# A change to a kernel

A Trainium2 kernel in Tile. Each change is traced through the code before it is run; then its result is given, and at the end why.

## The inputs

The reference program's inputs, by name, type and shape:

~~~text
x: float32 [1, 128, 256]
ctx_768: float32 [1, 12544, 192]
L0_xattn_Wq: float32 [256, 256]
L0_xattn_bq: float32 [256]
L0_xattn_Wk: float32 [192, 256]
L0_xattn_bk: float32 [256]
L0_xattn_Wv: float32 [192, 256]
L0_xattn_bv: float32 [256]
L0_xattn_W1: float32 [256, 512]
L0_xattn_b1: float32 [512]
L0_xattn_W2: float32 [512, 256]
L0_xattn_b2: float32 [256]
L0_attn_c_attn_w: float32 [256, 768]
L0_attn_c_attn_b: float32 [768]
L0_attn_c_proj_w: float32 [256, 256]
L0_attn_c_proj_b: float32 [256]
L0_ffn_Wg: float32 [256, 8]
L0_ffn_bg: float32 [8]
L0_ffn_W1: float32 [8, 256, 1024]
L0_ffn_b1: float32 [8, 1024]
L0_ffn_W2: float32 [8, 1024, 256]
L0_ffn_b2: float32 [8, 256]
L1_xattn_Wq: float32 [256, 1024]
L1_xattn_Wk: float32 [192, 1024]
L1_xattn_Wv: float32 [192, 1024]
L1_xattn_Wo: float32 [1024, 256]
L1_xattn_bo: float32 [256]
L1_attn_W: float32 [256, 256]
L1_ffn_router_kernel_DE: float32 [256, 8]
L1_ffn_kernel_gating_EDF: float32 [8, 256, 512]
L1_ffn_kernel_up_EDF: float32 [8, 256, 512]
L1_ffn_kernel_down_EFD: float32 [8, 512, 256]
~~~

## The kernel

This version passes the check below. Parts that the changes do not touch are left out, as marked.

~~~python
from contextlib import ExitStack, contextmanager
import concourse.bass as bass
import concourse.tile as tile
from concourse import mybir
from concourse.masks import make_identity
from concourse._compat import with_exitstack
F32 = mybir.dt.float32
AF = mybir.ActivationFunctionType
ALU = mybir.AluOpType
AX = mybir.AxisListType
P = 128
D = 256
C = 192
SK = 12544
NH = 16
NE = 8
KB = 512
SB = 1024
# ... lines 19 to 25 left out
def perceiver(ctx: ExitStack, tc: tile.TileContext, a: dict, out: bass.AP):
    nc = tc.nc
    const = ctx.enter_context(tc.tile_pool(name="const", bufs=1))
    ring = ctx.enter_context(tc.tile_pool(name="ring", bufs=RING))
    xp = ctx.enter_context(tc.tile_pool(name="xp", bufs=2))
    small = ctx.enter_context(tc.tile_pool(name="small", bufs=4))
    banks = {}
    @contextmanager
    def psum_pool(name, w):
        with tc.tile_pool(name=name, bufs=2, space=bass.MemoryType.PSUM) as pool:
            banks["pool"], banks["w"] = pool, w
            yield pool
    def ps_s(name):
        return banks["pool"].tile([P, 2, KB], F32, tag="s", name=name)
    def ps_w(name):
        return banks["pool"].tile([P, KB], F32, tag="w", name=name, bufs=banks["w"])
    def slot(name):
        return ring.tile([P, 2 * KB], F32, tag="p", name=name)
    def slot_weight(name, ap):
        k, n = ap.shape
# ... lines 46 to 48 left out
    ps_wide, ps_t, ps_mm = ps_s, ps_w, ps_w
    def weight(pool, name, ap, tag=None):
        k, n = ap.shape
# ... lines 52 to 54 left out
    def context_weight(pool, name, ap):
        n = ap.shape[1]
        lo = pool.tile([P, n], F32, tag=name + "_lo", name=name + "_lo")
        hi = pool.tile([P, n], F32, tag=name + "_hi", name=name + "_hi")
        nc.sync.dma_start(lo, ap[0:P, :])
        nc.sync.dma_start(hi[0:64, :], ap[P:C, :])
        nc.sync.dma_start(hi[64:P, :], ap[P:C, :])
        return lo, hi
# ... lines 63 to 77 left out
    for u in range(2):
        nc.vector.tensor_reduce(
            parity[:, u : u + 1], headmask.rearrange("p (i u) -> p u i", u=2)[:, u, :], AX.X, ALU.add
# ... lines 81 to 94 left out
    def add_row(ps, off, n, start=False, rows=rows):
        nc.tensor.matmul(ps, ones[0:1, :], rows[0:1, off : off + n], start=start, stop=True)
# ... lines 97 to 99 left out
    def layernorm(x, name, bank=None):
# ... lines 101 to 106 left out
        if bank is None:
            table(AF.Exp, name + "_table")
# ... lines 109 to 112 left out
        return xn, transposed(xp, xn, 2, name + "T", tag="xnT", bank=bank)
    def transposed(pool, t, n, name, tag, bank=None, **kw):
        tT = pool.tile([P, n, P], F32, tag=tag, name=name, **kw)
        for g in range(0, n, 4):
            m = min(4, n - g)
            pt = ps_t(f"{name}_ps{g}") if bank is None else bank
# ... lines 119 to 122 left out
    def residual(x, ps, name):
        y = xp.tile([P, D], F32, tag="x", name=name)
        nc.vector.tensor_tensor(y, ps, x, ALU.add)
        return y
    def normalised(pool, acc, hd, name):
# ... lines 128 to 130 left out
        nc.vector.tensor_tensor(
            o, acc[:, :, 0:hd], rden.unsqueeze(2).to_broadcast([P, NH, hd]), ALU.mult
        )
        return o.rearrange("p h d -> p (h d)")
    NS = (SK + SB - 1) // SB
    def load_context(pool, name, s, bufs, queue=None, place=None):
        k0 = s * SB
        n = min(SB, SK - k0)
        h = n // 2
        if place is None:
            lo = pool.tile([P, SB], F32, tag="ctx_lo", name=name + "_lo", bufs=bufs)
            hi = pool.tile([P, SB // 2], F32, tag="ctx_hi", name=name + "_hi", bufs=bufs)
        else:
            lo, hi = place(name + "_lo"), place(name + "_hi")
        queue = queue or nc.sync
        queue.dma_start(lo[:, :n], a["ctxT"][0:P, k0 : k0 + n])
        for r in range(2):
            queue.dma_start(
# ... lines 149 to 166 stand in the diff
        def tiled():
            for kc in range(h // P):
                ks = slice(kc * P, (kc + 1) * P)
# ... lines 170 to 183 stand in the diff
        m = src.shape[1]
        for i in range(m):
            nc.tensor.transpose(pt[:, i * P : (i + 1) * P], src[:, i, :], ident)
        return pt[:, : m * P].rearrange("p (m q) -> p m q", q=P)
    def spread_column(dst, col):
        nc.tensor.transpose(dst, col.to_broadcast([P, P]), ident)
    def evacuated(i, dst, src):
        if i:
            nc.scalar.copy(dst, src)
        else:
            nc.vector.tensor_copy(dst, src)
    def router(logits, name, then=None):
        nmax = small.tile([P, 1], F32, tag="r_nmax", name=name + "_nmax")
        nc.vector.tensor_reduce(nmax, logits, AX.X, ALU.max, negate=True)
        pr = small.tile([P, NE], F32, tag="r_e", name=name + "_e")
        nc.scalar.activation(pr, logits, AF.Exp, bias=nmax)
        tot = small.tile([P, 1], F32, tag="r_tot", name=name + "_tot")
        nc.vector.tensor_reduce(tot, pr, AX.X, ALU.add)
        rtot = small.tile([P, 1], F32, tag="r_rtot", name=name + "_rtot")
        nc.vector.reciprocal(rtot, tot)
        if then is not None:
# ... lines 205 to 208 left out
        for i in range(2):
            m = small.tile([P, 1], F32, tag=f"r_m{i}", name=f"{name}_m{i}")
            nc.vector.tensor_reduce(m, prob, AX.X, ALU.max)
            at = small.tile([P, NE], F32, tag=f"r_at{i}", name=f"{name}_at{i}")
            nc.vector.scalar_tensor_tensor(at, prob, m, rank, ALU.is_equal, ALU.mult)
            first = small.tile([P, 1], F32, tag=f"r_first{i}", name=f"{name}_first{i}")
            nc.vector.tensor_reduce(first, at, AX.X, ALU.max)
            oh = small.tile([P, NE], F32, tag=f"r_oh{i}", name=f"{name}_oh{i}")
            nc.vector.tensor_scalar(oh, at, first, None, ALU.is_equal)
            best.append((m, oh))
            if i == 0:
                rest = small.tile([P, NE], F32, tag="r_rest", name=name + "_rest")
                nc.vector.scalar_tensor_tensor(rest, oh, -2.0, prob, ALU.mult, ALU.add)
                prob = rest
        return best
    def combined(best, ws, scale, name):
# ... lines 225 to 227 left out
        nc.vector.scalar_tensor_tensor(w2, best[1][1], ws[1], w, ALU.mult, ALU.add)
# ... lines 229 to 231 left out
    with tc.tile_pool(name="l0w", bufs=1) as lw:
# ... lines 233 to 238 left out
        with tc.tile_pool(name="l0x", bufs=1) as work, ExitStack() as ps0:
            pp = ps0.enter_context(psum_pool("ps0", 2))
            AHEAD, LAG = 4, 13
            NV = 5
            sbs = [(j, s) for j in range(2) for s in range(NS)]
            groups = [(m, g) for m, (j, s) in enumerate(sbs) for g in range(min(SB, SK - s * SB) // 256)]
            per_octet = len(groups) // 2
            first = [t % per_octet % 10 == 0 for t in range(len(groups))]
            last = [t + 1 == len(groups) or first[t + 1] for t in range(len(groups))]
            range_of, start_of = [], []
            for t in range(len(groups)):
                if first[t]:
                    start_of.append(t)
                range_of.append(len(start_of) - 1)
            last_of = [t for t in range(len(groups)) if last[t]]
            kTs, ps, mx, spreads, kept, os, deferred = {}, {}, {}, {}, {}, {}, {}
# ... lines 255 to 265 left out
            def queries(j, xnT, pq):
# ... lines 267 to 271 left out
                nc.vector.tensor_scalar(
                    qT, pq[:, :P], cols[:, COL_BQ + j : COL_BQ + j + 1], 0.25, ALU.add, ALU.mult
# ... lines 274 to 276 left out
            def bank_m(name):
                return pp.tile([P, KB], F32, tag="m", name=name, bufs=1)
            def bank_o(name):
                return pp.tile([P, KB], F32, tag="o", name=name, bufs=1)
# ... lines 281 to 284 left out
            def pieces(t):
# ... lines 286 to 289 left out
                if g == 0:
                    ctxs[m] = load_context(work, f"x0_ctx{m}", s, 2, None if m else nc.scalar)
                    kTs[m] = work.tile([P, SB], F32, tag="kT", name=f"x0_kT{m}", bufs=3)
                lo, hi, h = ctxs[m]
# ... lines 294 to 296 left out
                filling = t < LAG - 1 + AHEAD
                def keys_out(r, src):
                    dst = kTs[m][:, r * h : (r + 1) * h]
                    if filling:
                        nc.scalar.activation(dst, src[:, :h], AF.Identity, bias=bias)
                    else:
                        nc.vector.tensor_scalar(dst, src[:, :h], bias, None, ALU.add)
# ... lines 304 to 307 left out
                def first_half(kind, make, w, evacuate):
                    bank = spare if kind == "v" and m < 2 else None
                    unit = make(f"x0_{kind}{m}", w, ctxs[m], j, bank)
                    tiled, whole, out = work_of[kind]
                    tiled.append(unit[1])
                    whole.append(lambda: unit[2](0))
                    out.append(lambda: evacuate(0, unit[0][0]))
                    deferred[m, kind] = lambda: unit[2](1), lambda: evacuate(1, unit[0][1])
                def second_half(kind):
                    for part, f in zip(work_of[kind][1:], deferred.pop((m, kind))):
                        part.append(f)
                short = s == NS - 1
                if g == 0:
                    first_half("k", project_keys, xwk, keys_out)
                if g == 1 or short:
                    second_half("k")
                if g == 2 or short:
                    first_half("v", project_values, xwv, values_out)
# ... lines 326 to 328 left out
            def scores(t):
                m, g = groups[t]
                st = [ps_s(f"x0_s{t}_{k}") for k in range(2)]
                for c in range(2):
                    ks = slice((2 * g + c) * P, (2 * g + c + 1) * P)
                    for i in range(4):
                        rs = slice(32 * i, 32 * i + 32)
                        nc.tensor.matmul(
                            st[i // 2][:, i % 2, 256 * c : 256 * c + 256], kTs[m][rs, ks],
                            qz[rs, sbs[m][0]].rearrange("p u q -> p (u q)"), start=True, stop=True,
                        )
                return st
            def keep(t, st):
                b = range_of[t]
                ps[t] = [slot(f"x0_p{t}_{k}") for k in range(2)]
                if t == start_of[b] + 1:
                    mx[b] = work.tile([P, 2, 2, KB], F32, tag="mx", name=f"x0_mx{b}")
                for k in range(2):
                    nc.scalar.copy(ps[t][k], st[k].rearrange("p a n -> p (a n)"))
                    if first[t]:
                        continue
                    m = mx[b][:, 1 - k]
                    old = ps[t - 1][1 - k].rearrange("p (a n) -> p a n", a=2) if t == start_of[b] + 1 else m
                    if b:
                        nc.vector.tensor_tensor(m, st[1 - k], old, ALU.max)
                if b == 0 and not first[t]:
                    for k in range(2):
                        m = mx[b][:, k]
                        new, old = (ps[i][k].rearrange("p (a n) -> p a n", a=2) for i in (t, t - 1))
                        nc.vector.tensor_tensor(m, new, old if t == 1 else m, ALU.max)
            def fold(b):
                spreads[b] = work.tile([P, 4, 256], F32, tag="spread", name=f"x0_spread{b}", bufs=2)
                for k in (1, 0):
                    dst, m = spreads[b][:, 2 * k : 2 * k + 2], mx[b][:, k].rearrange("p a (c n) -> p a c n", c=2)
                    if last_of[b] - start_of[b] < 9:
                        nc.vector.tensor_reduce(dst, m.rearrange("p a c n -> p a n c"), AX.X, ALU.max)
                    else:
                        nc.vector.tensor_tensor(dst, m[:, :, 0], m[:, :, 1], ALU.max)
            def range_maximum(b):
                for k in (1, 0):
                    free = last_of[b] + 1 - LAG + 2 >= start_of[b] - 1
# ... lines 370 to 395 left out
            def shift(engine, t, k, banks, by):
                if banks.stop > banks.start:
                    v = ps[t][k].rearrange("p (a c n) -> p a c n", a=2, c=2)[:, banks]
                    n = banks.stop - banks.start
                    engine.tensor_tensor(v, v, by[:, banks].unsqueeze(2).to_broadcast([P, n, 2, 256]), ALU.add)
# ... lines 401 to 406 left out
            def exponent(t, k):
                nc.scalar.activation(ps[t][k], ps[t][k], AF.Exp)
            def attend(t):
                m, g = groups[t]
                b = range_of[t]
                if first[t]:
                    os[b] = bank_o(f"x0_o{b}")
                p = ps.pop(t)
                v = vs[m % NV]
                for c in range(2):
                    for u in range(2):
                        for i in range(4):
                            n0 = KB * (i % 2) + 256 * c + P * u
                            nc.tensor.matmul(
                                os[b][32 * i : 32 * i + 32, u * P : (u + 1) * P],
                                v[:, 2 * g + c, 17 * (2 * i + u) : 17 * (2 * i + u) + 32],
                                p[i // 2][:, n0 : n0 + P],
                                start=(first[t] and c == 0 and u == 0), stop=(last[t] and c == 1),
                                skip_group_check=True,
                            )
# ... lines 427 to 452 left out
            with tc.manual_schedule():
                tiled, whole, k_out = pieces(0)
# ... lines 455 to 457 left out
                _, xnT = layernorm(x, "ln0", early[:, 0])
# ... lines 459 to 462 left out
                for t in range(len(groups) + LAG + 1):
# ... lines 464 to 469 left out
                    spread = range_spread(b) if b is not None else None
# ... lines 471 to 485 left out
                    ahead = [f for n in behind(t) for f in pieces(n)]
# ... lines 487 to 512 left out
            with tc.manual_schedule():
                xw1 = slot_weight("xw1", a["L0_xattn_W1"])
                xw2 = slot_weight("xw2", a["L0_xattn_W2"])
                pb = ps_mm("bvb_ps")
# ... lines 517 to 521 left out
                firstk, pairs = {}, {}
                def load_pair(n):
                    hi = slot(f"k0_hi{n}")
                    for s in range(n, min(n + 2, NS)):
                        k0, h = s * SB, min(SB, SK - s * SB) // 2
                        lo = slot(f"k0_lo{s}")
# ... lines 528 to 534 left out
                def first_keys():
                    for s in range(NS):
                        h = pairs[s][2]
                        pk, tiled, whole = project_keys(f"k0_{s}", kw, pairs[s], 0)
# ... lines 539 to 592 left out
                _, xnT = layernorm(x, "ln1")
        def expert_weights(e):
            return (
                [slot_weight(f"f0_w1_{e}_{c}", a["L0_ffn_W1"][e, c * P : (c + 1) * P]) for c in range(2)],
                [slot_weight(f"f0_w2_{e}_{c}", a["L0_ffn_W2"][e, c * 512 : (c + 1) * 512]) for c in range(2)],
            )
        experts = {}
        with tc.tile_pool(name="l0a", bufs=1) as work, tc.manual_schedule():
# ... lines 601 to 605 left out
            for j in (0, 2, 1, 3):
# ... lines 607 to 612 left out
                if j < 2:
                    qT = work.tile([P, P], F32, tag="qT", name=f"a0_qT{j}", bufs=2)
                    nc.vector.tensor_scalar(qT, pq[:, :P], b, 0.25, ALU.add, ALU.mult)
# ... lines 616 to 619 left out
            pv = ps_mm("a0_pv")
            for c in range(2):
                nc.tensor.matmul(pv[:, :D], xnT[:, c, :], caw[c][:, 0, 2 * D : 3 * D], start=(c == 0), stop=False)
            add_row(pv[:, :D], ROW_AV, D)
# ... lines 624 to 628 left out
            for g in range(2):
                for u in range(2):
                    for i in range(4):
                        rs = slice(32 * i, 32 * i + 32)
                        nc.tensor.matmul(
                            st[i // 2][:, i % 2, 2 * g + u, :], qz[rs, g, u, :], kT[rs, g, :], start=True, stop=True
                        )
            ps = []
            fill(1)
            for k in range(2):
                sm = work.tile([P, 8, P], F32, tag="sm", name=f"a0_sm{k}", bufs=2)
                nc.vector.tensor_tensor(
                    sm, st[k].rearrange("p a b n -> p (a b) n"), causal.unsqueeze(1).to_broadcast([P, 8, P]), ALU.add
# ... lines 642 to 644 left out
                p = work.tile([P, 8, P], F32, tag="ap", name=f"a0_p{k}", bufs=2)
                for e in range(8):
                    nc.scalar.activation(p[:, e], sm[:, e], AF.Exp, bias=nmax[:, e : e + 1])
                ps.append(p)
# ... lines 649 to 651 left out
            nc.vector.tensor_copy(v[:, :, 0:16], pv[:, :D].rearrange("p (h d) -> p h d", d=16))
            fill(4)
            load_pair(8)
            for g in range(2):
                pT = transposed(
                    work, ps[g].rearrange("p e n -> p (e n)"), 8, f"a0_pT{g}", tag="apT", bufs=2
# ... lines 658 to 679 left out
    lw = ctx.enter_context(tc.tile_pool(name="l1w", bufs=1))
# ... lines 681 to 685 left out
    with tc.tile_pool(name="l0f", bufs=2) as work, tc.manual_schedule():
        experts[2] = expert_weights(2)
        _, xnT = layernorm(x, "ln2")
# ... lines 689 to 702 left out
        def between(e, st):
            hb = work.tile([P, 8, P], F32, tag="hb", name=f"f0_hb{e}")
            b1 = cols[:, COL_B1 + 8 * e : COL_B1 + 8 * e + 8]
            nc.vector.tensor_tensor(hb, st, b1.unsqueeze(2).to_broadcast([P, 8, P]), ALU.add)
# ... lines 707 to 718 left out
        nc.vector.tensor_scalar(den, best[0][0], best[1][0], 1e-6, ALU.add, ALU.add)
# ... lines 720 to 722 left out
        hT = between(0, st)
        for e in range(NE):
            if e + 1 < NE:
                st = up(e + 1)
                nextT = between(e + 1, st)
# ... lines 728 to 735 left out
            if e == 0:
                pb = ps_mm("f0_pb")
                nc.tensor.matmul(pb[:, :D], weT, b2, start=True, stop=True)
                x = residual(x, pb[:, :D], "x3_b")
            if e + 3 < NE:
                experts[e + 3] = expert_weights(e + 3)
            elif e == NE - 1:
# ... lines 743 to 745 left out
            nc.vector.scalar_tensor_tensor(y, py[:, :D], we[:, e : e + 1], x, ALU.mult, ALU.add)
            x = y
            hT = nextT
    with tc.tile_pool(name="l1x", bufs=1) as work:
        ywk = context_weight(work, "ywk", a["L1_xattn_Wk"])
        ywv = context_weight(work, "ywv", a["L1_xattn_Wv"])
        PASSES, LAG = NH // 2, NS + 1
        periods = [(j, s) for j in range(PASSES) for s in range(NS)]
        NP = len(periods)
        ctxs, kTs, vs, ps, mx, sums, spreads, os = {}, {}, {}, {}, {}, {}, {}, {}
        folded, negm, final, ywo = {}, {}, {}, []
        qT = work.tile([P, 8, P], F32, name="x1_qT")
        with tc.manual_schedule():
            ywq = [slot_weight(f"ywq{c}", a["L1_xattn_Wq"][c * P : (c + 1) * P]) for c in range(2)]
            fill(2)
            _, xnT = layernorm(x, "ln3")
            fill(1)
            def queries(j0, j1):
                pq = ps_mm(f"x1_pq{j0}")
                for j in range(j0, j1):
                    for c in range(2):
                        nc.tensor.matmul(
                            pq[:, (j - j0) * P : (j - j0 + 1) * P], ywq[c][:, 0, j * P : (j + 1) * P],
                            xnT[:, c, :], start=(c == 0), stop=(c == 1),
                        )
                nc.vector.tensor_scalar(
                    qT[:, j0:j1, :].rearrange("p j n -> p (j n)"), pq[:, : (j1 - j0) * P], 0.125, None, ALU.mult
                )
            queries(0, 1)
        oT = work.tile([P, 8, P], F32, name="x1_oT")
        def tiles_of(s):
            n = min(SB, SK - s * SB) // P
            return [(0, 4), (4, 4)] if n == 8 else [(0, n)]
# ... lines 779 to 790 stand in the diff
                    nc.scalar.copy(dst, pk[r][:, :h])
# ... lines 792 to 803 stand in the diff
                )
            return tiled, whole, out
        def scores(t):
            j, s = periods[t]
            sts = []
            for i, (c0, n) in enumerate(tiles_of(s)):
                st = ps_s(f"x1_s{t}_{i}")
                for c in range(n):
                    ks = slice((c0 + c) * P, (c0 + c + 1) * P)
                    for u in range(2):
                        rs = slice(64 * u, 64 * u + 64)
                        nc.tensor.matmul(
                            st[:, u, c * P : (c + 1) * P], kTs[t][rs, ks], qT[rs, j, :], start=True, stop=True
                        )
                sts.append(st[:, :, : n * P])
# ... lines 819 to 825 stand in the diff
                mx[j] = work.tile([P, 2, KB], F32, tag="mx", name=f"x1_mx{j}")
            def copy(i):
                nc.scalar.copy(scores_kept(ps[t][i], sts[i].shape[2] // P), sts[i])
            def maximum(i):
                n = sts[i].shape[2] // P
                if s == 0 and i == 0:
# ... lines 832 to 846 stand in the diff
                between()
            if len(sts) == 2:
                maximum(1)
                copy(1)
            maximum(0)
        def fold(j):
            folded[j] = work.tile([P, 2, P], F32, tag="folded", name=f"x1_folded{j}")
            nc.vector.tensor_reduce(folded[j], mx[j].rearrange("p a (c q) -> p a q c", q=P), AX.X, ALU.max)
        def pass_maximum(j):
            pt = turned(ps_w(f"x1_mt{j}"), folded[j])
            negm[j] = small.tile([P, 2], F32, tag="negm", name=f"x1_negm{j}")
            nc.vector.tensor_reduce(negm[j], pt, AX.X, ALU.max, negate=True)
        def pass_spread(j):
            spreads[j] = work.tile([P, 2, P], F32, tag="spread", name=f"x1_spread{j}", bufs=2)
            if j == PASSES - 1:
# ... lines 862 to 889 stand in the diff
                    for u in range(2):
                        us = slice(64 * u, 64 * u + 64)
                        n0 = KB * u + c * P
                        nc.tensor.matmul(
                            o[us, 0:P], vs[t][:, c0 + c, us], p[:, n0 : n0 + P],
                            start=(c0 + c == 0 and (s == 0 or not whole)),
                            stop=(c0 + c == total - 1 and (s == NS - 1 or not whole)), skip_group_check=True,
                        )
            return o
# ... lines 899 to 905 stand in the diff
                total = final["sums"]
                if s == NS - 1:
                    return
                if s == 0 and i == 0:
                    nc.vector.tensor_copy(total, scores_kept(p, n))
                    return
                if (s, i) == (NS - 2, len(tiles) - 1):
                    sums[j] = work.tile([P, 2, KB], F32, tag="wide", name="x1_allsums")
                nc.vector.tensor_tensor(sums.get(j, total), scores_kept(p, n), total, ALU.add)
                return
            v = p.rearrange("p (a c q) -> p a q c", a=2, q=P)[:, :, :, :n]
            part = work.tile([P, 2, P], F32, tag="part", name=f"x1_part{t}_{i}", bufs=3)
            nc.vector.tensor_reduce(part, v, AX.X, ALU.add)
# ... lines 919 to 925 stand in the diff
            j, s = periods[t]
            if j == PASSES - 1:
                return
            if s == 0:
                os[j] = work.tile([P, P], F32, tag="o", name=f"x1_oacc{j}", bufs=2)
                nc.vector.tensor_copy(os[j], o[:, 0:P])
            else:
                nc.vector.tensor_tensor(os[j], o[:, 0:P], os[j], ALU.add)
        def pass_end(j):
            pd = ps_w(f"x1_den{j}")
            parts = [(sums[j], c) for c in range(sums[j].shape[2] // P)]
            if j == PASSES - 1:
                n = tiles_of(NS - 1)[0][1]
                parts += [(scores_kept(ps[NP - 1][0], n), c) for c in range(n)]
            for i, (part, c) in enumerate(parts):
                for u in range(2):
                    nc.tensor.matmul(
                        pd[64 * u : 64 * u + 64, 0:P], ones[:, 0:64], part[:, u, c * P : (c + 1) * P],
                        start=(i == 0), stop=(i == len(parts) - 1), skip_group_check=True,
                    )
            if j < PASSES - 1:
                nc.vector.reciprocal(pd[:, 0:P], pd[:, 0:P])
                nc.vector.tensor_tensor(oT[:, j, :], os[j], pd[:, 0:P], ALU.mult)
            else:
                os[j] = work.tile([P, P], F32, tag="o", name=f"x1_rden{j}", bufs=2)
                nc.vector.reciprocal(os[j], pd[:, 0:P])
        def projected(j0, j1):
            for j in range(j0, j1):
# ... lines 954 to 961 stand in the diff
                if before == NP - 1:
                    pass_end(PASSES - 1)
                o = attend(before) if 0 <= before else None
                if 0 < t <= NP and periods[t - 1][1] == NS - 1:
                    pass_spread(periods[t - 1][0])
                if t == NP + 1:
                    context(t)
                    ywo.extend(
                        slot_weight(f"ywo{i}", a["L1_xattn_Wo"][512 * i : 512 * i + 512]) for i in range(2)
                    )
                if t == NP + 3:
                    for c in range(2):
                        nc.tensor.matmul(
                            final["both"][:, 1, D : 2 * D], ones, awT[:, c, :], start=(c == 0), stop=(c == 1)
                        )
                    projected(0, PASSES - 1)
                if t != NP + 1 and (NS <= t + 1 < NP or 0 <= e + 1 < NP):
                    context(t)
                k = keys(t + 1) if NS <= t + 1 < NP else None
                if t < NS:
                    kTs[t] = firstk[t]
                v = values(e + 1) if 0 <= e + 1 < NP else None
                sts = scores(t) if live else None
# ... lines 985 to 988 left out
                if 0 <= e < NP and periods[e][1] == 0:
                    shifted(e)
                if 0 <= e + 1 < NP and periods[e + 1][1]:
                    shifted(e + 1)
                late = 0 <= e < NP and periods[e][1] < 2
                if 0 <= e < NP and not late:
                    exponents(e)
                    if e == NP - 1:
                        table(AF.Sqrt, "ln4_table0")
                if o is not None:
                    added(before, 0)
                    if not end:
                        added(before, 1)
                    attended(before, o)
                short = k and v and periods[t + 1][1] == NS - 1
# ... lines 1004 to 1011 left out
                if live:
                    keep(t, sts, evicted if short else None)
                if t < NS:
# ... lines 1015 to 1017 left out
                if end:
                    fold(periods[t][0])
                if late:
                    exponents(e)
                if short:
                    k[2](0)
                elif k and v:
# ... lines 1025 to 1028 left out
                final_v = v and t == NP - 1
# ... lines 1030 to 1033 left out
                if end:
                    pass_maximum(periods[t][0])
                if o is not None:
                    if end:
                        added(before, 1)
                    del ps[before]
# ... lines 1040 to 1044 left out
                if 0 < before and periods[before - 1][1] == NS - 1:
                    pass_end(periods[before - 1][0])
            nc.vector.tensor_tensor(oT[:, PASSES - 1, :], final["both"][:, 0, 0:P], os[PASSES - 1], ALU.mult)
            projected(PASSES - 1, PASSES)
            py = final["both"][:, 1]
            add_row(py[:, :D], ROW_BO, D)
            x = residual(x, py[:, :D], "x4")
            wsum = final["both"][:, 1, D : 2 * D]
    with tc.tile_pool(name="l1a", bufs=1) as work, tc.manual_schedule():
        xn, xnT = layernorm(x, "ln4")
        ps = ps_mm("a1_ps")
        for c in range(2):
            nc.tensor.matmul(ps[:, :P], xnT[:, c, :], xnT[:, c, :], start=(c == 0), stop=(c == 1))
        nmax = small.tile([P, 1], F32, tag="s_nmax", name="a1_nmax")
        nc.vector.tensor_reduce(nmax, ps[:, :P], AX.X, ALU.max, negate=True)
# ... lines 1060 to 1062 left out
        nc.scalar.activation(ex, ps[:, :P], AF.Exp, bias=nb, scale=1.0 / 16.0)
        table(AF.Sqrt, "ln5_table0")
        tot = small.tile([P, 1], F32, tag="s_tot", name="a1_tot")
        nc.vector.tensor_reduce(tot, ex, AX.X, ALU.add)
# ... lines 1067 to 1073 left out
        nc.vector.tensor_reduce(vs, vac, AX.X, ALU.add)
# ... lines 1075 to 1077 left out
        nc.vector.tensor_reduce(ss, sp, AX.X, ALU.add)
        ss1 = small.tile([P, 1], F32, tag="s_ss1", name="a1_ss1")
        nc.vector.tensor_scalar(ss1, ss, 1e-9, None, ALU.add)
        rs = small.tile([P, 1], F32, tag="s_rs", name="a1_rs")
        nc.vector.reciprocal(rs, ss1)
        spn = work.tile([P, P], F32, name="a1_spn")
        nc.vector.tensor_scalar(spn, sp, rs, None, ALU.mult)
# ... lines 1085 to 1091 left out
        nc.vector.scalar_tensor_tensor(y, wsum, vs1, x, ALU.mult, ALU.add)
        x = y
    with tc.tile_pool(name="l1f", bufs=2) as work, tc.manual_schedule():
        _, xnT = layernorm(x, "ln5")
# ... lines 1096 to 1125 left out
        nc.scalar.activation(e2, dif, AF.Exp)
        table(AF.Silu, "f1_table")
        den = small.tile([P, 1], F32, tag="den", name="f1_den")
        nc.vector.tensor_scalar(den, e2, 1.0, None, ALU.add)
# ... lines 1130 to 1133 left out
        for e in range(NE):
# ... lines 1135 to 1143 left out
            nc.vector.scalar_tensor_tensor(y, py[:, :D], we[:, e : e + 1], x, ALU.mult, ALU.add)
# ... lines 1145 to 1189 left out
~~~

## The check

Each version is built for the chip and then run in the instruction-level simulator with its race detector on. The run must end, and the outputs must be finite and agree with the reference within bounds. A version can fail by a data race, a semaphore race, a deadlock, NaN or inf, wrong values, a read of memory that it has not written, or a refusal by the build. The simulator fills memory that was never written with NaN and refuses most reads of bytes that still belong to an earlier tile. Tile gives a tile its slot at its first write; tiles of one tag take their slots in the order in which the code first writes them, while other ready work may be reordered; a deadlock over slots is found when the kernel is built. The race detector takes semaphore waits and drains, with what follows from them, as order. Queue order serves between TensorE's matmuls and transposes, except in the row-tile case below; on another engine it does not order a compute instruction's write after an earlier compute instruction's read, whatever the distance. It also counts as data races, when nothing orders them, two engines on one PSUM bank and 32-partition quadrant, reads included; two matmuls from different row tiles of one tiling mode into one bank and quadrant; and two Pool instructions in which different Q7 cores both read or both write the same 16 partitions, the cores being counted from each operand's start partition. A wait on an engine's compute instruction covers its earlier compute instructions. Most reads of SBUF or PSUM bytes last written under another tensor's name are refused, padding included.

## Change 1, to the kernel above

~~~diff
--- before.py
+++ after.py
@@ -149,18 +149,18 @@
                 hi[64 * r : 64 * r + 64, :h], a["ctxT"][P:C, k0 + r * h : k0 + (r + 1) * h]
             )
         return lo, hi, h
-    def project_keys(name, wk, cx, j, bank=None):
+    def project_keys(name, wk, cx, j, bank=None, ahead=True):
         lo, hi, h = cx
         ps = [(bank or ps_w)(f"{name}_{r}") for r in range(2)]
         js = slice(j * P, (j + 1) * P)
         def tiled():
             for r in range(2):
                 rs = slice(64 * r, 64 * r + 64)
-                nc.tensor.matmul(ps[r][:, :h], wk[1][rs, js], hi[rs, :h], start=True, stop=False)
+                nc.tensor.matmul(ps[r][:, :h], wk[1][rs, js], hi[rs, :h], start=ahead, stop=not ahead)
         def whole(r):
-            nc.tensor.matmul(ps[r][:, :h], wk[0][:, js], lo[:, r * h : (r + 1) * h], start=False, stop=True)
+            nc.tensor.matmul(ps[r][:, :h], wk[0][:, js], lo[:, r * h : (r + 1) * h], start=not ahead, stop=ahead)
         return ps, tiled, whole
-    def project_values(name, wv, cx, j, bank=None):
+    def project_values(name, wv, cx, j, bank=None, ahead=True):
         lo, hi, h = cx
         ps = [(bank or ps_w)(f"{name}_{r}") for r in range(2)]
         js = slice(j * P, (j + 1) * P)
@@ -170,14 +170,14 @@
                 for r in range(2):
                     rs = slice(64 * r, 64 * r + 64)
                     nc.tensor.matmul(
-                        ps[r][:, ks], hi[rs, ks], wv[1][rs, js], start=(kc == 0), stop=False,
+                        ps[r][:, ks], hi[rs, ks], wv[1][rs, js], start=(ahead and kc == 0), stop=not ahead,
                         skip_group_check=True,
                     )
         def whole(r):
             for kc in range(h // P):
                 nc.tensor.matmul(
                     ps[r][:, kc * P : (kc + 1) * P], lo[:, r * h + kc * P : r * h + (kc + 1) * P],
-                    wv[0][:, js], start=False, stop=True, skip_group_check=True,
+                    wv[0][:, js], start=(not ahead and kc == 0), stop=ahead, skip_group_check=True,
                 )
         return ps, tiled, whole
     def turned(pt, src):
@@ -779,12 +779,12 @@
         def context(t):
             place = slot if t >= NP and (t - NP) % 3 == 2 else None
             ctxs[t] = load_context(work, f"x1_ctx{t}", (t + 1) % NS, 2, place=place)
-        def keys(t):
+        def keys(t, ahead=True):
             j, s = periods[t]
             kTs[t] = work.tile([P, SB], F32, tag="kT", name=f"x1_kT{t}", bufs=2)
             cx = ctxs[t - 1]
             h = cx[2]
-            pk, tiled, whole = project_keys(f"x1_k{t}", ywk, cx, j)
+            pk, tiled, whole = project_keys(f"x1_k{t}", ywk, cx, j, ahead=ahead)
             def out(r):
                 dst = kTs[t][:, r * h : (r + 1) * h]
                 if r:
@@ -792,12 +792,12 @@
                 else:
                     nc.vector.tensor_copy(dst, pk[r][:, :h])
             return tiled, whole, out
-        def values(t):
+        def values(t, ahead=True):
             j, s = periods[t]
             vs[t] = work.tile([P, 8, P], F32, tag="v", name=f"x1_v{t}", bufs=3)
             cx = ctxs[t + LAG - 2]
             n = cx[2] // P
-            pv, tiled, whole = project_values(f"x1_v{t}", ywv, cx, j)
+            pv, tiled, whole = project_values(f"x1_v{t}", ywv, cx, j, ahead=ahead)
             def out(r):
                 nc.scalar.copy(
                     vs[t][:, r * n : (r + 1) * n, :].rearrange("p k d -> p (k d)"), pv[r][:, : n * P]
@@ -819,7 +819,7 @@
             return sts
         def scores_kept(p, n):
             return p.rearrange("p (a n) -> p a n", a=2)[:, :, : n * P]
-        def keep(t, sts, between=None):
+        def keeping(t, sts):
             j, s = periods[t]
             ps[t] = [slot(f"x1_p{t}_{i}") for i in range(len(sts))]
             if s == 0:
@@ -832,15 +832,19 @@
                     return
                 old = scores_kept(ps[t][0], 4) if s == 0 else mx[j][:, :, : n * P]
                 nc.vector.tensor_tensor(mx[j][:, :, : n * P], sts[i], old, ALU.max)
-            if j == 0:
-                for i in range(len(sts)):
-                    copy(i)
-                for i in range(len(sts)):
-                    if s or i:
-                        n = sts[i].shape[2] // P
-                        m = mx[j][:, :, : n * P]
-                        old = scores_kept(ps[t][0], 4) if s == 0 else m
-                        nc.vector.tensor_tensor(m, scores_kept(ps[t][i], n), old, ALU.max)
+            def first_maximum(i):
+                if s or i:
+                    n = sts[i].shape[2] // P
+                    m = mx[j][:, :, : n * P]
+                    old = scores_kept(ps[t][0], 4) if s == 0 else m
+                    nc.vector.tensor_tensor(m, scores_kept(ps[t][i], n), old, ALU.max)
+            return copy, maximum if j else first_maximum
+        def keep(t, sts, between=None):
+            copy, maximum = keeping(t, sts)
+            if periods[t][0] == 0:
+                for f in (copy, maximum):
+                    for i in range(len(sts)):
+                        f(i)
                 return
             copy(0)
             if between is not None:
@@ -862,28 +866,42 @@
                 final["sums"] = ps_s("x1_sums")
                 final["both"] = ps_s("x1_both")
             pb = ps_w(f"x1_mb{j}")
-            if j == PASSES - 1:
-                final["spread"] = pb
+            final["spread"] = pb
             for u in range(2):
                 spread_column(pb[:, u * P : (u + 1) * P], negm[j][:, u : u + 1])
             nc.scalar.copy(spreads[j].rearrange("p u q -> p (u q)"), pb[:, : 2 * P])
+        done = set()
+        def once(*what):
+            new = what not in done
+            done.add(what)
+            return new
+        def shift(t, i, beside=False):
+            j, s = periods[t]
+            tiles = tiles_of(s)
+            if i >= len(tiles) or not once("shift", t, i):
+                return
+            n = tiles[i][1]
+            v = ps[t][i].rearrange("p (a c q) -> p a c q", a=2, q=P)[:, :, :n, :]
+            engine, by = nc.gpsimd, spreads[j]
+            if beside:
+                engine, by = nc.vector, final["spread"][:, : 2 * P].rearrange("p (u q) -> p u q", q=P)
+            engine.tensor_tensor(v, v, by.unsqueeze(2).to_broadcast([P, 2, n, P]), ALU.add)
         def shifted(t):
             j, s = periods[t]
-            for i, (p, (c0, n)) in enumerate(zip(ps[t], tiles_of(s))):
-                v = p.rearrange("p (a c q) -> p a c q", a=2, q=P)[:, :, :n, :]
-                engine, by = nc.gpsimd, spreads[j]
-                if j == PASSES - 1 and (i == 0 or s == 0):
-                    engine, by = nc.vector, final["spread"][:, : 2 * P].rearrange("p (u q) -> p u q", q=P)
-                engine.tensor_tensor(v, v, by.unsqueeze(2).to_broadcast([P, 2, n, P]), ALU.add)
+            for i in range(2):
+                shift(t, i, j == PASSES - 1 and (i == 0 or s == 0))
+        def exponent(t, i):
+            tiles = tiles_of(periods[t][1])
+            if i < len(tiles) and once("exponent", t, i):
+                v = scores_kept(ps[t][i], tiles[i][1])
+                nc.scalar.activation(v, v, AF.Exp)
         def exponents(t):
-            j, s = periods[t]
-            for p, (c0, n) in zip(ps[t], tiles_of(s)):
-                v = scores_kept(p, n)
-                nc.scalar.activation(v, v, AF.Exp)
-        def attend(t):
+            for i in range(2):
+                exponent(t, i)
+        def attend(t, bank=None):
             j, s = periods[t]
             whole = j == PASSES - 1
-            o = final["both"][:, 0] if whole else ps_w(f"x1_o{t}")
+            o = final["both"][:, 0] if whole else ps_w(f"x1_o{t}") if bank is None else bank
             total = sum(n for c0, n in tiles_of(s))
             for p, (c0, n) in zip(ps[t], tiles_of(s)):
                 for c in range(n):
@@ -899,7 +917,7 @@
         def added(t, i):
             j, s = periods[t]
             tiles = tiles_of(s)
-            if i >= len(tiles):
+            if i >= len(tiles) or not once("added", t, i):
                 return
             p, n = ps[t][i], tiles[i][1]
             if j == PASSES - 1:
@@ -919,7 +937,7 @@
             if s == 0 and i == 0:
                 sums[j] = part
                 return
-            total = work.tile([P, 2, P], F32, tag="sums", name=f"x1_sums{t}_{i}", bufs=2)
+            total = work.tile([P, 2, P], F32, tag="sums", name=f"x1_sums{t}_{i}", bufs=3)
             nc.gpsimd.tensor_tensor(total, sums[j], part, ALU.add)
             sums[j] = total
         def attended(t, o):
@@ -954,8 +972,143 @@
                 nc.tensor.matmul(
                     final["both"][:, 1, :D], oT[:, j, :], ywo[j // 4][:, j % 4, :], start=(j == 0), stop=False
                 )
+        through = []
+        rest = []
+        def two_periods(t):
+            at = periods[t][1]
+            ends, ends_later, begins = at == NS - 1, at == NS - 2, at == 0
+            b = [t - LAG, t + 1 - LAG]
+            nx = [u + 2 for u in b]
+            j = periods[t][0] - begins
+            def first_part():
+                os_ = []
+                for u in b[: 1 if begins else 2]:
+                    if u >= 0:
+                        os_.append((u, attend(u)))
+                while through:
+                    pass_end(through.pop())
+                return os_
+            def taken(os_):
+                for u, o in os_:
+                    attended(u, o)
+                    del ps[u]
+                    if periods[u][1] == NS - 1:
+                        through.append(periods[u][0])
+            os_ = first_part()
+            context(t)
+            context(t + 1)
+            if not ends and not begins:
+                for u in nx[: 1 if ends_later else 2]:
+                    shifted(u)
+            kTs[t] = kTs.get(t) or firstk[t]
+            sts = scores(t)
+            k, v = keys(t + 1), values(t + 1 - NS)
+            k[0]()
+            v[0]()
+            if not begins:
+                while rest:
+                    added(*rest.pop(0))
+            taken(os_)
+            copy, maximum = keeping(t, sts)
+            copy(0)
+            two = len(sts) == 2
+            if begins or ends:
+                if begins:
+                    maximum(1)
+                    copy(1)
+                else:
+                    maximum(0)
+                    fold(j)
+                for f in k[1:]:
+                    for r in range(2):
+                        f(r)
+                pass_maximum(j)
+                v[1](0)
+                pass_spread(j)
+                v[1](1)
+                for r in range(2):
+                    v[2](r)
+                first, second = (b[1], nx) if begins else (nx[0], nx[1:])
+                shift(first, 0, True)
+                shift(first, 1)
+                for u in second:
+                    shifted(u)
+                while rest:
+                    added(*rest.pop(0))
+                exponents(first)
+                for i in range(2):
+                    added(first, i)
+                if begins:
+                    exponents(nx[0])
+                    added(nx[0], 0)
+            else:
+                for f in (k, v):
+                    for r in range(2):
+                        f[1](r)
+                if ends_later:
+                    k[2](1)
+                    for r in range(2):
+                        v[2](r)
+                maximum(1)
+                copy(1)
+                if ends_later:
+                    k[2](0)
+                    maximum(0)
+                    exponents(nx[0])
+                    for i in range(2):
+                        added(nx[0], i)
+                else:
+                    maximum(0)
+                    exponent(nx[0], 0)
+                    for r in range(2):
+                        k[2](r)
+                    exponent(nx[0], 1)
+                    for r in range(2):
+                        v[2](r)
+                    exponents(nx[1])
+                    for i in range(2):
+                        added(nx[0], i)
+                    added(nx[1], 0)
+            k, v = keys(t + 2, False), values(t + 2 - NS, False)
+            for f in (k, v):
+                for r in range(2):
+                    f[1](r)
+            if begins:
+                late = [(b[1], attend(b[1], ps_s(f"x1_o{b[1]}")[:, 0]))]
+            k[0]()
+            v[0]()
+            if ends:
+                exponent(nx[1], 0)
+            for r in range(2):
+                k[2](r)
+            for r in range(2):
+                v[2](r)
+            if begins:
+                taken(late)
+                added(nx[0], 1)
+            elif ends:
+                added(nx[1], 0)
+            elif not ends_later:
+                added(nx[1], 1)
+            sts = scores(t + 1)
+            copy, maximum = keeping(t + 1, sts)
+            copy(0)
+            if ends or begins:
+                exponents(nx[1])
+                rest.extend((nx[1], i) for i in range(2))
+            if len(sts) == 2:
+                maximum(1)
+                copy(1)
+            maximum(0)
+            if ends_later:
+                fold(j)
+        PAIRED = range(NS - 1, NP - 2)
         with tc.manual_schedule():
             for t in range(NP + LAG):
+                if t in PAIRED:
+                    if (t - PAIRED[0]) % 2 == 0:
+                        two_periods(t)
+                    continue
                 before, live = t - LAG, t < NP
                 e = before + 1
                 end = live and periods[t][1] == NS - 1
~~~

### Trace

1. The hunks in order.
- `project_keys`, `project_values`: `ahead` swaps which group of matmuls carries `start`; tag "w" banks.
- `keys`, `values`: pass `ahead` on.
- `keeping` split out of `keep`: "mx", ring slots.
- `pass_spread`: `final["spread"] = pb` on every pass.
- `once`, `shift`, `exponent`: each (t, i) done once, on `ps` slots; `attend` may take a `bank`.
- `added`: `once`, "sums" bufs 2 to 3.
- `two_periods`, `PAIRED`: two periods per trip.

2. Constants: NS = 13, the last chunk has 256 columns (h = 128, one tile entry of 2), PASSES = 8, NP = 104, LAG = 14. `PAIRED = range(12, 102)`, so pairs begin at t = 12, 14, ..., 100. Their `at` runs 12 (ends), 1, 3, 5, 7, 9, 11 (ends_later), 0 (begins), 2, ..., 10, 12.

3. Does `ahead=False` accumulate correctly? Keys: `whole(r)` writes `[:, :h]` with start=True, then `tiled` adds with start=False. Values: `start=(not ahead and kc == 0)`; kc 0 clears the bank's bits, and kc 1 to 3 find them clear and overwrite. The Trainium skill's PSUM page states that a matmul without the first flag overwrites where the bit is clear and adds where set, so `tiled` then adds. Row tile r writes only `ps[r]`, a separate bank, so the two row tiles of one unit's `tiled` never meet in a bank. Sums are correct.

4. Does each period get shift, exponent, add and attend once, in order? Pair t has b = t-14, t-13 and nx = t-12, t-11.
- Ends, t = 38: b has s = 11, 12; nx has s = 0, 1. `first` = nx[0] is shifted after `pass_spread(j)`, with j the pass of t, which is also the pass of period 26.
- Ends_later, t = 24: nx = 12, 13, s = 12 and s = 0; only nx[0] is shifted. Begins, t = 26: b[1] = 13 is `first`, shifted after `pass_spread(1-0)`: j = 2-1 = 1, the pass of 13. Then nx = 14, 15.
- Regular, t = 16: b = 2, 3; nx = 4, 5 shifted, exponentiated, added.
- After ends or begins, `rest` holds nx[1] and is drained before `taken` does `del ps[u]`, since that period is b[1] of the next pair.
No period is lost.

5. First pair, t = 12: b = -2, -1 are guarded by `u >= 0`. `kTs.get(12) or firstk[12]` takes `firstk[12]`; later t find an entry, written by `keys(t+2)` of the pair before. `keys(13)` reads `ctxs[12]` and `values(0)` reads `ctxs[0+12]`, loaded by `context(12)`. Pass 0 uses `first_maximum`, which reads the kept copies, and `copy(0)` comes first.

6. Handover at t = 102: pair 100 made `keys(102)`, `values(89)`, attended 86 and 87, and finished nx = 88, 89. The old loop attends 88, shifts 90 and builds `keys(103)`, `values(90)`; its repeats on 88 and 89 are stopped by `once`. `through` is empty, as 86 and 87 have s = 8, 9. Pass 6 ends at u = 90, handled by the old loop. No gap.

7. Does tag "w" deadlock? The pool has 8 banks and "s" takes 4, so "w" can have at most 4. Regular order: o0, o1, pk0, pk1, pv0, pv1, with `taken(os_)` after `v[0]()`. With 4 slots, pv0 waits for `attended` of o0. That VectorE work needs only the attends, earlier on the PE queue, and before it on VectorE stand `pass_end`, which reads an earlier PE result, and the `rest` adds, which need earlier exponents. No instruction ahead of `attended` waits for pv0. With `pd` in front (7 tiles) the same holds, since `pd`'s readers precede too. Begins and ends add `mt` and `mb`: they need pk0 and pk1, released by `k[2]` just before. The second half needs pv0, pv1, mt, mb, released by `v[2]`, the reduce, the copy and `shift(first, 0, True)`, all earlier. The exact `w` is passed in a left-out line.

8. Tag "s" in begins: scores(t) takes both slots. For s = 0, `maximum(0)` returns at once, so leaving it out loses nothing; `copy(0)`, `maximum(1)`, `copy(1)` free both. The late `ps_s` attend takes one, and `taken(late)` precedes scores(t+1). `[:, 0]` is one bank of [P, 512], and only columns 0:128 are written and read.

9. "sums" with 3 slots. Begins: the last total of pass j - 1 stays until `pass_end` in the next pair; A (s0,1), B (s1,0), C (s1,1) follow. B's add frees A's slot, so C fits. Were C instead to wait for `pass_end`, that PE work needs attends of s = 1, 2, whose shifts precede C on GpSimd, so it would still come. Ends: last, A, B make three; C is behind `first_part`'s `pass_end` in the next pair.

10. Others. "vs" 3: in begins t-13 is read late, t-12 takes the third slot, t-11 is evacuated after the late attend. "kT" 2: kT[t+2] takes the slot of kT[t] after scores(t). "ctx" 2: both readers of the previous pair are ahead on PE. "o" 2: os[j-1] and os[j]. "mx" and "folded" 1: fold precedes the next pass's first maximum; `pass_maximum` precedes the next fold. Ring: live periods t-13..t give 25 + 2 = 27 slots in begins, the old loop's own peak.

11. Does the wider use of `final["spread"]` race? VectorE's shift and ScalarE's copy both read `pb`, one bank; Tile orders two engines within one PSUM tensor. GpSimd's shift reads `spreads[j]` in SBUF, so no PSUM operand reaches Pool. In-place shift, exponent, reduce and attend on one slot are ordered by tracked accesses.

12. Space: "sums" grows by one [P, 256] fp32 tile, 1 KiB per partition. The total cannot be formed from the printed lines. Line 1015 under `if t < NS` and other left-out loop lines no longer run at t = 12; their content is not shown.

13. Weighing: no fault was met. The riskiest new access is pv0 and pv1 taking banks still held by o0 and o1; it closes through `taken(os_)`, which waits only on earlier PE work. Second is C's slot, closed by B's read of A. The forecast is a pass, with residual risk in slot handling and the left-out lines.

Verdict before the run: it passes the check (chance of passing: 75 in 100).

### Result

The version passed the check.

## Why change 1 passed

A near version deadlocked:

~~~text
DeadlockException: Deadlock detected!
Tile x1_o13_7440 (needed by I-7441, InstMatmult from kernel.py::911) is waiting for a slot of tag 'w' of pool 'ps1' (bufs=4); all of that tag's slots are held by x1_k28_0_7425, x1_k28_1_7426, x1_v15_0_7428, x1_v15_1_7429.
Tile x1_ctx29_hi_7548 (needed by I-7550, InstDMACopy from kernel.py::148) is waiting for a slot of tag 'ctx_hi' of pool 'l1x' (bufs=2); all of that tag's slots are held by x1_ctx27_hi_7335, x1_ctx28_hi_7543.
If the tiles on a line above must be live at the same time, raise bufs= for their tag or give some of them another tag.
  line 1339, in kernel: with tile.TileContext(nc) as tc:
~~~

From that version to this one:

~~~diff
--- before.py
+++ after.py
@@ -899,8 +899,8 @@
             for i in range(2):
                 exponent(t, i)
-        def attend(t):
+        def attend(t, bank=None):
             j, s = periods[t]
             whole = j == PASSES - 1
-            o = final["both"][:, 0] if whole else ps_w(f"x1_o{t}")
+            o = final["both"][:, 0] if whole else ps_w(f"x1_o{t}") if bank is None else bank
             total = sum(n for c0, n in tiles_of(s))
             for p, (c0, n) in zip(ps[t], tiles_of(s)):
@@ -1075,5 +1075,5 @@
                     f[1](r)
             if begins:
-                late = [(b[1], attend(b[1]))]
+                late = [(b[1], attend(b[1], ps_s(f"x1_o{b[1]}")[:, 0]))]
             k[0]()
             v[0]()
~~~

The tightest place is the second half of a `begins` pair. At t = 26, `keys(t + 2, False), values(t + 2 - NS, False)` make x1_k28 and x1_v15, and the `f[1](r)` loop first writes all four banks of tag "w" (bufs=4 in the message). Their only releases, `k[2](r)` and `v[2](r)`, need `k[0]()` and `v[0]()`, which stand after the late `attend(b[1], ...)` on the TensorE queue.

The near version called `attend(b[1])` there, so its output took a fifth "w" tile through `ps_w(f"x1_o{t}")`. That is the first line of the message: x1_o13 waits, with the slots held by x1_k28_0, x1_k28_1, x1_v15_0 and x1_v15_1. The second line is likely a consequence: `keys(28)` reads `ctxs[27]`, and its remaining matmuls are stuck behind that attend.

Here `ps_s(f"x1_o{b[1]}")[:, 0]` supplies the bank. Tag "s" has 2 slots; `copy(0)`, `maximum(1)` and `copy(1)` have read both tiles of `scores(t)` earlier, and `taken(late)` precedes `scores(t + 1)`, which needs two. The deciding rule comes from code and message: a tile may not wait for slots whose release is queued behind its own writer.

On a chip. No chip run of this version is shown, and a pass in the simulator leaves that open.

The trace in hindsight. Step 8 decided it: the late attend takes a tag "s" slot that the copies and maximum have freed, and `taken(late)` hands it back before `scores(t + 1)`. It did not say that all four "w" banks are full at that point, and step 13 ranked pv0 and pv1 behind o0 and o1 as the riskiest access, although the late attend sat closer to a cycle. The recounts hold, the 27 ring slots and the 1 KiB of "sums" included. Step 7 rested on an unseen `w`; the message gives bufs=4. The pass under the check also settles the unprinted RING in step 10, and in step 12 the space total and the skipped lines under `if t < NS`.

To carry over. When a change starts several accumulations early and finishes them later, count the slots of their tag at every instruction queued between the first write and the finishing matmul. Under `tc.manual_schedule()`, a tile of the same tag first written there deadlocks if those accumulations hold every slot.
